# A change to a kernel

A Trainium2 kernel in raw Bass. Each change is traced through the code before it is run; then its result is given, and at the end why.

## The kernel

This version passes the check below. Parts that the changes do not touch are left out, as marked.

~~~python
import concourse.bass as bass
from concourse import mybir
from contextlib import ExitStack
from math import comb as binomial
FP32 = mybir.dt.float32
F32R = mybir.dt.float32r
I32 = mybir.dt.int32
ALU = mybir.AluOpType
ACT = mybir.ActivationFunctionType
AX = mybir.AxisListType
P = 128
STEPS = 8
DT = 1.0 / STEPS
EPS = 1e-5
BABY = 3
LAG = 5
RING = 6
SETS = [[0, 1], [2, 3], [4, 5], [6]]
SLOTS = 256
def build(nc, x, adj, alpha, w, d, fc_w, fc_b, router_w, w1, b1, w2, b2, comb_rows, parted, out):
    B, N, D = x.shape
    E = router_w.shape[0]
    NT = N // P
    GB = 2
    GROUPS = B // GB
    T = NT * GB
# ... lines 27 to 33 left out
    with ctx:
        def sb(name, shape, dt=FP32):
            return ctx.enter_context(nc.sbuf_tensor(name, shape, dt))
        def sem(name):
            return ctx.enter_context(nc.semaphore(name))
        ident = sb("ident", [P, P])
        cols = sb("cols", [P, NT + E + 2 + E])
        A_COL, B1_COL, D_COL, FB_COL, RT_COL = 0, NT, NT + E, NT + E + 1, NT + E + 2
        node = sb("node", [P, 6, NT])
        ones = sb("ones", [P, P], F32R)
        before = sb("before", [P, P], F32R)
# ... lines 45 to 47 left out
        bias = sb("bias", [P, NT, BABY, D])
        w1s = sb("w1s", [P, 2, E, D], F32R)
        w2s = sb("w2s", [P, 2, E, D], F32R)
# ... lines 51 to 58 left out
        xg = sb("xg", [P, NT, GB, D])
# ... lines 60 to 64 left out
        Q = sb("Q", [P, BABY, NT, GB, D])
        y1 = Q[:, 2]
        x1 = Q[:, 0]
        Rp = Q[:, 2].rearrange("p t b c -> p (t b) c")
# ... lines 69 to 76 stand in the diff
        rstd = sb("rstd", [P, 2, T])
        shift = sb("shift", [P, 2, T])
# ... lines 79 to 90 left out
        scs = sb("scs", [P, RING, 2, N], F32R)
        Lns = scs[:, 0:NT, :, :].rearrange("p r s n -> p s r n")
        y2s = scs[:, 0:NT].rearrange("p r s n -> p (r s n)")[:, 0:2 * T * D] \
# ... lines 94 to 104 left out
        comb_out = xg[0:GB * V, 2:4, :, :].rearrange("p t b c -> p (t b c)")
# ... lines 106 to 109 left out
        STREAMS, SET_TILES = [], []
        for members in SETS:
            lo = STREAMS[-1][1] if STREAMS else 0
            SET_TILES.append(2 * len(members) * T * P // SLOTS + E - 1)
            STREAMS.append((lo, lo + SET_TILES[-1]))
        TILES = STREAMS[-1][1]
# ... lines 116 to 128 stand in the diff
        moved = spare[:, T * E:2 * T * E].rearrange("p (t e) -> p t e", e=E)
        full = spare[:, 2 * T * E:3 * T * E]
# ... lines 131 to 144 left out
        where = sb("where", [P, GROUPS - 1, 2, T], I32)
        gate = sb("gate", [P, GROUPS - 1, 2, T])
        z_slots, y_slots, res_rows = parted
# ... lines 148 to 151 left out
        bank = [ctx.enter_context(nc.psum_tensor(f"bank{i}", [P, 512], FP32)) for i in range(8)]
# ... lines 153 to 171 left out
        xg_copied = sem("xg_copied")
# ... lines 173 to 179 left out
        q_mm, q_ready = sem("q_mm"), sem("q_ready")
        y2_hi, y2_lo = sem("y2_hi"), sem("y2_lo")
        y1_mm, y1_add = sem("y1_mm"), sem("y1_add")
        y1_hi, y1_lo = sem("y1_hi"), sem("y1_lo")
        xq_ready = sem("xq_ready")
        h8_mm, x1_add = sem("h8_mm"), sem("x1_add")
        z_ready, res_ready = sem("z_ready"), sem("res_ready")
# ... lines 187 to 199 left out
        zeros_ready, zeroed = sem("zeros_ready"), [sem(f"zeroed{s}") for s in range(len(SETS))]
        before_ready, b2_rows_in = sem("before_ready"), sem("b2_rows_in")
        pads_ready = sem("pads_ready")
        marks_ready, place_mm, place_read = sem("marks_ready"), sem("place_mm"), sem("place_read")
# ... lines 204 to 210 stand in the diff
        w1_ready, w2_ready = sem("w1_ready"), sem("w2_ready")
        tz_mm, tz_hi, tz_lo = sem("tz_mm"), sem("tz_hi"), sem("tz_lo")
        tu_mm, tu_gelu, th_hi, th_lo = sem("tu_mm"), sem("tu_gelu"), sem("th_hi"), sem("th_lo")
        td_mm, ty_half, ty_ready = sem("td_mm"), sem("ty_half"), sem("ty_ready")
# ... lines 215 to 217 left out
        last_add, last_stored = sem("last_add"), sem("last_stored")
# ... lines 219 to 226 left out
        MISC = 7
        TZ_BANK, TU_BANK, TD_BANK = 4, 5, 6
        PIECES = 24
        DENSE = GROUPS + 1
# ... lines 231 to 237 left out
        Z_FIRST = {g: (4, 6, 8, 12) for g in range(GROUPS + 1)}
        for g in (1, 2, 3, 5, 7):
            Z_FIRST[g] = (6, 7, 9, 14)
        Z_FIRST[GROUPS] = (5, 6, 8, None)
        STEPS_AT, LOAD_AT = {}, {}
# ... lines 243 to 249 stand in the diff
                    g, j = g + 1, 0
        for stream, (g, j) in enumerate(STARTS):
            lay(stream, g, j)
        TAIL = max([j for g, j in STEPS_AT if g == GROUPS] + [16]) + 1
        MIX_AT = {place: (n // NT, n % NT) for n, place in enumerate(MIXES)}
        LEFT = [(n // NT, n % NT // 2) for n in range(len(MIXES), NT * SPARSE) if n % 2]
        def tiles_below(count, r):
            return (count - r + 1) // 2
        def pieces(g):
            return range(TAIL) if g == GROUPS else range(PIECES) if g else range(T, PIECES)
# ... lines 260 to 266 stand in the diff
            return bool(late)
        H8_BANK = {g: [2, 3, 0, 1] if shared_banks(g) else [4, 5, 6, 2] for g in range(GROUPS)}
# ... lines 269 to 276 left out
        def _(sp):
# ... lines 278 to 281 left out
            def next_x(g):
                sp.wait_ge(x0_ready, g)
                sp.wait_ge(xg_copied, g)
# ... lines 285 to 290 left out
            for k, src in ((B1_COL, b1), (RT_COL, router_w)):
# ... lines 292 to 303 left out
            def zero(s):
                count = SET_TILES[s]
# ... lines 306 to 314 stand in the diff
                first = SLOTS * (i - STREAMS[s][0])
                sp.dma_start(tile_in[:, i % 3], z_slots[s][first:first + SLOTS, :].rearrange("(k p) c -> p k c", p=P)) \
                    .then_inc(tile_loaded[i % 3], 16)
            def store_tile(i, s):
                sp.wait_ge(ty_ready, i + 1)
                first = SLOTS * (i - STREAMS[s][0])
# ... lines 321 to 327 stand in the diff
                for b in range(GB):
                    if h > 0:
                        sp.wait_ge(out_stored[b], 16 * h)
                    else:
# ... lines 332 to 338 stand in the diff
                sp.dma_start(out_v[h, b], outs[:, b, :, :]).then_inc(out_stored[b], 16)
            for g in range(GROUPS + 1):
                for j in pieces(g):
                    for s, t, u, q in steps(g, j):
                        lo, hi = STREAMS[s]
                        i = t + 2 if t is not None else hi
                        if i < hi:
                            load_tile(i, s)
                        if q is not None:
# ... lines 348 to 355 stand in the diff
                        store(MIX_AT[(g, j)][0], MIX_AT[(g, j)][1] // 2)
                    if g == 0 and j == 18:
# ... lines 358 to 360 left out
                    if g < GROUPS - 2 and j == PIECES - 3:
# ... lines 362 to 364 left out
            def replicate(k, count, b, e):
                first = rep(b * E + e)
                dst = bass.AP(first.tensor, first.offset, [list(first.ap[0]), [N, count], [1, N]])
# ... lines 368 to 381 left out
            for b in range(GB):
                sp.wait_ge(last_add, b + 1)
                sp.dma_start(out_v[SPARSE, b], last_out[:, :, b, :]).then_inc(last_stored, 16)
# ... lines 385 to 388 left out
            for b in range(GB):
                sp.wait_ge(out_stored[b], 16 * SPARSE)
            sp.wait_ge(last_stored, 32)
        @block.gpsimd
        def _(pool):
            nc.gpsimd.memset(ident[:, :], 0.0).then_inc(pool_own, 1)
            nc.gpsimd.memset(outs[:, 0, NT - 1, :], -1.0).then_inc(pool_own, 1)
            pool.wait_ge(pool_own, 1)
            nc.gpsimd.affine_select(out=ident[:, :], in_=ident[:, :], compare_op=ALU.not_equal, fill=1.0,
# ... lines 398 to 409 left out
            def inverse_root(n, g):
                pool.wait_ge(ln_ve[n], g + 1)
                nc.gpsimd.tensor_tensor(rstd[:, n, :], ve[:, n, :], nhalf[:, :], ALU.pow).then_inc(ln_rstd[n], 1)
# ... lines 413 to 422 stand in the diff
                    pool.wait_ge(where_ready[s], SETS[s].index(h) + 1)
                    if h == SETS[s][0]:
                        pool.wait_ge(zeroed[s], 16)
                for t in range(T):
# ... lines 427 to 433 stand in the diff
                    for r in range(2):
                        pool.wait_ge(tile_stored[r], 16 * tiles_below(STREAMS[s][1], r))
# ... lines 436 to 438 left out
                for n in range(first, last):
# ... lines 440 to 443 left out
                    for k in range(2):
                        nc.gpsimd.indirect_dma_start(
                            out=gath[:, i % NT, k, :], out_offset=None,
                            in_=y_slots[s],
                            in_offset=bass.IndirectOffsetOnAxis(ap=where[:, h, k, t * GB + b:t * GB + b + 1], axis=0),
                        ).then_inc(fetched[i % NT], 16)
            inverse_root(0, 0)
# ... lines 451 to 462 stand in the diff
                    spread_rows(g - 1, 0)
        @block.scalar
        def _(act):
            def high(dst, src):
                return nc.scalar.activation(dst, src, ACT.Copy)
            act.wait_ge(cols_ready, 1)
            nc.scalar.activation(node[:, 0, :], cols[:, A_COL:A_COL + NT], ACT.Exp, scale=-1.0).then_inc(sig_exp, 1)
            def scale_x0(g):
                act.wait_ge(ln_rstd[0], 2 * g + 2)
                for t in range(T):
                    last = nc.scalar.activation(x0[:, t // GB, t % GB, :], xn[:, t // GB, t % GB, :], ACT.Identity,
                                                bias=shift[:, 0, t:t + 1], scale=rstd[:, 0, t:t + 1])
                last.then_inc(x0_ready, 1)
            def high_x0(g):
                act.wait_ge(x0_ready, g + 1)
                for b in range(GB):
                    high(x0s[:, 0, :, b], x0[:, :, b]).then_inc(x0_hi, 1)
            def copy_x(g):
                act.wait_ge(x0_ready, g + 1)
                if g > 0:
                    act.wait_ge(xq_ready, g)
                high(xg[:, :, :, :], xn[:, :, :, :]).then_inc(xg_copied, 1)
            def high_x0t(g, b, at=MISC):
                act.wait_ge(x0t_mm, GB * g + b + 1)
                high(GT[:, b, 0, 0, :], bank[at][:, :]).then_inc(x0t_hi, 1)
            def high_gt(g, k, turn):
                act.wait_ge(gt_mm, 2 * GB * g + turn + 1)
                high(GT[:, k // 2, 1 + k % 2, 0, :], bank[GT_BANK[k]][:, :]).then_inc(gt_hi, 1)
            def high_lt(k, tiles=range(NT)):
                for a in tiles:
                    act.wait_ge(lt_mm, NT * k + a + 1)
                    high(LT[:, k, 0, a, :], bank[4 + a][:, :]).then_inc(lt_hi, 1)
            def high_natural(t):
                act.wait_ge(lnat_ready, t + 1)
                high(Lns[:, 0, t], Lnat[:, t, :]).then_inc(lnat_hi, 1)
# ... lines 498 to 518 left out
            high(M[:, 0], SK.rearrange("p (j i) c -> p j i c", i=BABY)).then_inc(m_hi, 1)
            high_lt(2, [1])
            act.wait_ge(w12_in, 32)
            for k in range(2):
                high((w1s, w2s)[k][:, 0], w12_raw[:, k]).then_inc(wsp_hi, 1)
                high_lt(2, [2 + k])
# ... lines 525 to 536 stand in the diff
                act.wait_ge(zt_mm, GB * h + b + 1)
                high(zT[:, 0, b, :], bank[MISC][:, :]).then_inc(zt_hi, 1)
# ... lines 539 to 541 left out
            expert = {}
            def tile_step(stream, t, u, d):
                if t is not None:
                    if t == STREAMS[stream][0]:
# ... lines 546 to 571 stand in the diff
                h = g - 1
                z0, z1, lg, ps = Z_FIRST[g]
                if g > 0:
                    if j == 0 and g < GROUPS:
                        high_x0t(g, 1)
                    if j in (1, 3, 5, 7) and g < GROUPS:
# ... lines 578 to 581 left out
                    if j in (z0, z1):
                        high_z(h, (z0, z1).index(j))
                    if j == lg + 2:
                        route_tanh(h)
                if g == GROUPS:
                    return
                if j in (11, 15):
                    p = (j - 11) // 4
                    act.wait_ge(q_ready, T * g + NT * (p + 1))
                    high(y2s[:, 0, 2 * p:2 * p + 2], Q[:, 2, 2 * p:2 * p + 2]).then_inc(y2_hi, 1)
# ... lines 592 to 595 left out
                if j in (18, 19):
                    for t in (2 * (j - 18), 2 * (j - 18) + 1):
                        act.wait_ge(y1_add, NT * g + t + 1)
                        high(y1s[:, 0, t], y1[:, t]).then_inc(y1_hi, 1)
# ... lines 600 to 608 left out
            def copy_comb():
                act.wait_ge(ct_mm, 1)
                high(comb_out, bank[CT_BANK][0:GB * V, :]).then_inc(ct_copied, 1)
                high(combT, bank[CT_BANK][0:GB * V, :]).then_inc(ct_high, 1)
            def copy_sum(b):
# ... lines 614 to 618 left out
                high(yT[:, :], bank[SUM_BANK[b]][:, :]).then_inc(yt_copied, 1)
            def item_high(i):
# ... lines 621 to 623 left out
                high(scs[:, i % RING, 0, :], scaled[:, i % 3, :]).then_inc(sc_hi, 1)
            for r in range(2):
                act.wait_ge(tile_stored[r], 16 * tiles_below(TILES, r))
            for i in range(ITEMS):
# ... lines 628 to 631 left out
                nc.scalar.activation(hid[:, i % 2, :], bank[UP_BANK[i % 3]][:, :], ACT.Gelu,
                                     bias=cols[:, B1_COL + e:B1_COL + e + 1]).then_inc(gelu_done, 1)
# ... lines 634 to 642 left out
        def _(dve):
            v = nc.vector
            def low(dst, src, hi):
                return v.tensor_tensor(dst, src, hi.bitcast(FP32), ALU.subtract)
            def ln_stats(n, g, src, t):
                v.bn_stats(bn[:, n, t, :], src[:, t // GB, t % GB, :]).then_inc(ln_own[n], 1)
            def ln_var(n, g):
                mean_e, mean_o = bn[:, n, :, 1], bn[:, n, :, 4]
                if g > 0:
                    dve.wait_ge(ln_rstd[n], 2 * g)
                dve.wait_ge(ln_own[n], LN_OWN * g + T)
                v.tensor_tensor(mv[:, n, 1, :], mean_e, mean_o, ALU.subtract)
                v.tensor_tensor(mv[:, n, 2, :], bn[:, n, :, 2], bn[:, n, :, 5], ALU.add)
                v.tensor_tensor(mv[:, n, 0, :], mean_e, mean_o, ALU.add).then_inc(ln_own[n], 1)
                dve.wait_ge(ln_own[n], LN_OWN * g + T + 1)
                v.tensor_tensor(mv[:, n, 1, :], mv[:, n, 1, :], mv[:, n, 1, :], ALU.mult)
                v.tensor_scalar(mv[:, n, 0, :], mv[:, n, 0, :], -0.5, None, ALU.mult)
                v.tensor_scalar(mv[:, n, 2, :], mv[:, n, 2, :], 1.0 / D, EPS, ALU.mult, ALU.add).then_inc(ln_own[n], 1)
                dve.wait_ge(ln_own[n], LN_OWN * g + T + 2)
                v.scalar_tensor_tensor(out=ve[:, n, :], in0=mv[:, n, 1, :], scalar=0.25, in1=mv[:, n, 2, :],
                                       op0=ALU.mult, op1=ALU.add).then_inc(ln_ve[n], 1)
# ... lines 664 to 680 left out
            def low_lt(k, tiles=range(NT)):
                for a in tiles:
                    dve.wait_ge(lt_hi, NT * k + a + 1)
                    low(LT[:, k, 1, a, :], bank[4 + a][:, :], LT[:, k, 0, a, :]).then_inc(lt_lo, 1)
            def low_x0(g, b):
                dve.wait_ge(x0_hi, GB * g + b + 1)
                low(x0s[:, 1, :, b], x0[:, :, b], x0s[:, 0, :, b]).then_inc(x0_lo, 1)
            def low_x0t(g, b, at=MISC):
                dve.wait_ge(x0t_hi, GB * g + b + 1)
                low(GT[:, b, 0, 1, :], bank[at][:, :], GT[:, b, 0, 0, :]).then_inc(x0t_lo, 1)
# ... lines 691 to 699 left out
            v.tensor_copy(cols[:, 0:NT], bank[0][:, 0:NT]).then_inc(cols_ready, 1)
# ... lines 701 to 711 left out
            def low_natural(t):
                dve.wait_ge(lnat_hi, t + 1)
                low(Lns[:, 1, t], Lnat[:, t, :], Lns[:, 0, t]).then_inc(lnat_lo, 1)
# ... lines 715 to 722 left out
            v.tensor_copy(cols[:, NT:], bank[1][:, 2 * P:2 * P + E + 2 + E]).then_inc(cols_ready, 1)
# ... lines 724 to 734 left out
            v.tensor_scalar(ones[:, :], ident[:, :], 0.0, 1.0, ALU.mult, ALU.add).then_inc(ones_ready, 1)
# ... lines 736 to 801 left out
            low(M[:, 1], SK.rearrange("p (j i) c -> p j i c", i=BABY), M[:, 0]).then_inc(m_lo, 1)
# ... lines 803 to 814 left out
            v.tensor_tensor(v2_diag, bank[V2_BANK][:, :].rearrange("p (t c) -> p t c", c=P),
                            ident[:, :].unsqueeze(1).to_broadcast([P, NT, P]), ALU.mult).then_inc(v2_read, 1)
# ... lines 817 to 821 left out
            def low_weights(k):
                dve.wait_ge(wsp_hi, k + 1)
                low((w1s, w2s)[k][:, 1], w12_raw[:, k], (w1s, w2s)[k][:, 0])
            def split_b2():
                dve.wait_ge(b2_in, 16 * 4 * GB)
                step(v.tensor_copy(b2_high.bitcast(F32R), b2_raw[:, 1]))
                step(v.tensor_tensor(b2_high, b2_raw[:, 1], b2_high, ALU.subtract))
                step(v.tensor_copy(b2s[:, :, :], b2_raw[:, 0]))
                v.tensor_tensor(b2s[:, :, :], b2s[:, :, :].bitcast(FP32), b2_high, ALU.add).then_inc(small_ready, 1)
# ... lines 831 to 874 left out
            def place_start(h):
# ... lines 876 to 879 left out
                if n == 0:
                    v.tensor_scalar(place, within, 1.0 / SLOTS, None, ALU.mult)
                    v.tensor_scalar(count[:, now, :], total, 1.0 / SLOTS, None, ALU.mult).then_inc(place_read, 1)
# ... lines 883 to 915 left out
            def place_rows(h):
# ... lines 917 to 919 left out
                v.tensor_scalar(where[:, h, :, :], slot, float(SLOTS), None, ALU.mult).then_inc(where_ready[s], 1)
# ... lines 921 to 949 left out
            def low_z(h, b):
                dve.wait_ge(zt_hi, GB * h + b + 1)
                low(zT[:, 1, b, :], bank[MISC][:, :], zT[:, 0, b, :]).then_inc(zt_lo, 1)
            def low_y2(g, p):
                dve.wait_ge(y2_hi, 2 * g + p + 1)
                low(y2s[:, 1, 2 * p:2 * p + 2], Q[:, 2, 2 * p:2 * p + 2],
                    y2s[:, 0, 2 * p:2 * p + 2]).then_inc(y2_lo, 1)
            def low_y1(g, t):
                dve.wait_ge(y1_hi, NT * g + t + 1)
                low(y1s[:, 1, t], y1[:, t], y1s[:, 0, t]).then_inc(y1_lo, 1)
            def add_y1(g, t):
                dve.wait_ge(y1_mm, NT * g + t + 1)
                v.tensor_tensor(y1[:, t], bank[Y1_BANK[t]][:, 0:W].rearrange("p (b c) -> p b c", c=D),
                                Q[:, 1, t], ALU.add).then_inc(y1_add, 1)
            def add_x1(g, t):
                dve.wait_ge(h8_mm, NT * g + t + 1)
                v.tensor_tensor(x1[:, t], bank[H8_BANK[g][t]][:, 0:W].rearrange("p (b c) -> p b c", c=D),
                                Q[:, 0, t], ALU.add).then_inc(x1_add, 1)
            def x1_stats(g, t):
                dve.wait_ge(x1_add, NT * g + t + 1)
                for b in range(GB):
                    ln_stats(1, g, x1, GB * t + b)
            def add_q(g, i):
# ... lines 973 to 975 left out
                v.tensor_tensor(Q[:, :, t, b, :], src, bias[:, t], ALU.add).then_inc(q_ready, 1)
            def tile_step(stream, t, u, d):
                if d is not None:
                    if d == 0:
                        dve.wait_ge(b2_rows_in, 16)
                    if d == STREAMS[stream][0]:
                        dve.wait_ge(table_ready, stream + 1)
                    e = nc.values_load(table[0:1, d:d + 1], engines=[mybir.EngineType.DVE], min_val=0, max_val=E - 1)
                    dve.wait_ge(td_mm, d + 1)
                    if d >= 2:
                        dve.wait_ge(tile_stored[d % 2], 16 * (d // 2))
                    both = bank[TD_BANK][:, :].rearrange("p (k s c) -> p s k c", k=CH, s=2)
                    v.tensor_tensor(tile_y[:, d % 2], both[:, 0],
                                    b2_rows[:, bass.ds(e, 1), :].to_broadcast([P, CH, D]), ALU.add).then_inc(ty_half, 1)
                if t is not None:
                    dve.wait_ge(tz_hi, t + 1)
                    low(tile_z[:, 1, :], bank[TZ_BANK][:, 0:SLOTS], tile_z[:, 0, :]).then_inc(tz_lo, 1)
                if d is not None:
                    dve.wait_ge(ty_half, d + 1)
# ... lines 995 to 1001 stand in the diff
                if pair % 2 == 0:
# ... lines 1003 to 1016 left out
            def post(g, j):
                h = g - 1
                z0, z1, lg, ps = Z_FIRST[g]
                if g > 0 and g < GROUPS:
                    if j == 0:
                        low_x0t(g, 1)
                    if j in (1, 3, 5, 7):
                        low_gt(g, j // 2, j // 2)
                    if g < SPARSE and j in (4, 6):
                        norm_x_stats(g + 1, j // 2 - 2)
                    if g < SPARSE and j == 7:
# ... lines 1028 to 1035 stand in the diff
                    if j == lg:
                        route_start(h)
                    if j == lg + 1:
                        route_first(h)
                    if j == lg + 2:
                        route_second(h)
                        if g < GROUPS:
                            count_marks(h)
                    if j == lg + 3:
                        if g < GROUPS:
# ... lines 1046 to 1048 left out
                    if ps is not None:
# ... lines 1050 to 1052 left out
                            place_tiles(h)
                        if j == ps + 2:
# ... lines 1055 to 1101 stand in the diff
                    for stream, t, u, d in steps(g, j):
                        tile_step(stream, t, u, d)
                    if (g, j) in MIX_AT:
                        mix(*MIX_AT[(g, j)])
            def scale_item(i):
# ... lines 1107 to 1109 left out
                elif i in REP_ITEMS:
                    dve.wait_ge(rep_in[REP_ITEMS.index(i)], 16)
# ... lines 1112 to 1115 left out
            def item_low(i):
                dve.wait_ge(sc_hi, i + 1)
# ... lines 1118 to 1126 stand in the diff
                    item_low(i - 1)
                if (DENSE, i) in MIX_AT:
# ... lines 1129 to 1132 left out
            for n in range(len(MIXES), NT * SPARSE):
                mix(n // NT, n % NT)
        @block.tensor
        def _(pe):
            def mm3(dst, wh, wl, xh, xl, start, stop):
                pe.matmul(dst, wh, xh, start=start, stop=False)
                pe.matmul(dst, wh, xl, start=False, stop=False)
                return pe.matmul(dst, wl, xh, start=False, stop=stop)
            def nodes_product_tile(k, t):
                b, pw = k // 2, k % 2
                last = mm3(bank[GT_BANK[k]][:, :], x0s[:, 0, t, b, :], x0s[:, 1, t, b, :],
# ... lines 1144 to 1170 left out
            pe.transpose(bank[0][:, 0:NT], alpha_rows[:, :], ident[0:NT, 0:NT]).then_inc(rows_t, 1)
# ... lines 1172 to 1179 left out
            pe.transpose(bank[1][:, 2 * P:2 * P + R], rows[:, :], ident[0:R, 0:R]).then_inc(rows_t, 1)
            pe.wait_ge(w_in, 16)
            pe.transpose(bank[1][:, 0:P], w_raw[:, 0, :], ident[:, :]).then_inc(w_t, 1)
# ... lines 1183 to 1203 left out
            for c in range(BABY):
                times_powers(bank[CREP_BANK[c]], cols[:, FB_COL:FB_COL + 1].to_broadcast([P, P]), c).then_inc(crep_mm, 1)
# ... lines 1206 to 1229 left out
            def horner(src, banks, tiles, t, done):
                for m in tiles:
                    c = slice(t * P, (t + 1) * P)
                    last = mm3(bank[banks[t]][:, 0:W], LT[:, 2, 0, m, c], LT[:, 2, 1, m, c],
# ... lines 1234 to 1236 left out
            def feature_product(g, i):
# ... lines 1238 to 1241 left out
                if i >= 4:
                    pe.wait_ge(q_ready, T * g + i - 3)
                c = slice(t * P, (t + 1) * P)
                for k in range(BABY):
                    last = mm3(bank[GT_BANK[i % 4]][:, 0:BABY * D], GT[:, b, k, 0, c], GT[:, b, k, 1, c],
                               M[:, 0, :, k, :], M[:, 1, :, k, :], k == 0, k == BABY - 1)
                last.then_inc(q_mm, 1)
            def transpose_z(h, b):
                pe.wait_ge(z_ready, GB * h + b + 1)
                if b:
                    pe.wait_ge(zt_lo, GB * h + b)
# ... lines 1253 to 1259 stand in the diff
                for t in range(T):
                    for s in range(2):
                        c = slice((t // GB) * P, (t // GB + 1) * P)
                        last = pe.matmul(bank[MISC][:, t * C:(t + 1) * C], zT[:, s, t % GB, c], rts[:, :],
                                         start=(s == 0), stop=(s == 1))
                last.then_inc(lg_mm, 1)
            def count_rows(h):
# ... lines 1267 to 1270 left out
                pe.matmul(bank[MISC][:, 0:T * E], before[:, :], marks[:, 1:, :], start=True, stop=False)
                pe.matmul(bank[MISC][:, 0:T * E], ones[:, :], every, start=False, stop=True)
                pe.matmul(bank[MISC][:, T * E:T * E + E], ones[:, :], every[:, T - 1, :], start=True, stop=True) \
                    .then_inc(place_mm, 1)
            def tile_step(stream, t, u, d):
                if d is not None:
                    pe.wait_ge(th_lo, d + 1)
                    pe.wait_ge(w2_ready, d + 1)
                    if d >= 1:
                        pe.wait_ge(ty_ready, d)
# ... lines 1281 to 1289 stand in the diff
                    pe.wait_ge(tz_lo, u + 1)
# ... lines 1291 to 1297 stand in the diff
                    if t >= 1:
                        pe.wait_ge(tz_lo, t)
                    for k in range(CH):
                        last = pe.transpose(bank[TZ_BANK][:, k * P:(k + 1) * P], tile_in[:, t % 3, k, :], ident[:, :])
                    last.then_inc(tz_mm, 1)
            def piece(g, j):
                h = g - 1
                z0, z1, lg, ps = Z_FIRST[g]
                if g > 0:
                    if j == 0 and g < GROUPS:
                        pe.wait_ge(x0t_lo, GB * g + 1)
                        transpose_x0(1)
                    if j in (z0, z1):
                        transpose_z(h, (z0, z1).index(j))
# ... lines 1312 to 1315 left out
                if g == GROUPS:
                    return
                if j < T:
# ... lines 1319 to 1321 left out
                    if half == 0 and GT_BANK[k] in H8_BANK[h]:
                        pe.wait_ge(x1_add, NT * h + H8_BANK[h].index(GT_BANK[k]) + 1)
# ... lines 1324 to 1327 left out
                elif j < 20:
# ... lines 1329 to 1331 left out
                    pe.wait_ge(y2_lo, 2 * g + p + 1)
# ... lines 1333 to 1337 left out
                    for t in (2 * (j % 2), 2 * (j % 2) + 1):
                        if p == 0:
                            pe.wait_ge(q_ready, T * g + NT + t + 1)
# ... lines 1341 to 1379 left out
            for s in range(ITEMS + LAG):
# ... lines 1381 to 1395 left out
                if i >= 0:
                    b, e = i // E, i % E
                    pe.wait_ge(sc_lo, i + 1)
                    mm3(bank[SUM_BANK[b]][:, :], w2s[:, 0, e, :], w2s[:, 1, e, :],
                        scs[:, i % RING, 0, :], scs[:, i % RING, 1, :], False, e == E - 1).then_inc(down_mm, 1)
# ... lines 1401 to 1405 left out
def kernel(**inputs):
# ... lines 1407 to 1419 left out
    D = shape[2]
    rows = [SLOTS * (2 * len(members) * 2 * N // SLOTS + E - 1) for members in SETS]
    z_slots = [nc.dram_tensor(f"z_slots{s}", (r, D), _mybir.dt.float32, kind="Internal").ap() for s, r in enumerate(rows)]
    y_slots = [nc.dram_tensor(f"y_slots{s}", (r, D), _mybir.dt.float32, kind="Internal").ap() for s, r in enumerate(rows)]
    res_rows = nc.dram_tensor("res_rows", (B // 2 - 1, 128, N // 128, 2, D), _mybir.dt.float32, kind="Internal").ap()
# ... lines 1425 to 1429 left out
~~~

## The check

Each version is built for the chip and then run in the instruction-level simulator with its race detector on. The run must end, and the outputs must be finite and agree with the reference within bounds. A version can fail by a data race, a semaphore race, a deadlock, NaN or inf, wrong values, a read of memory that it has not written, or a refusal by the build. The simulator fills memory that was never written with NaN and refuses most reads of bytes that still belong to an earlier tile.

## Change 1, to the kernel above

~~~diff
--- before.py
+++ after.py
@@ -69,8 +69,8 @@
         scr = sb("scr", [P, 2, K, D])
         SK = scr[:, 0]
         crep = scr[:, 1]
-        z = scr[:, 0, 0:T, :].rearrange("p (t b) c -> p t b c", b=GB)
-        res = scr[:, 1, 0:T, :].rearrange("p (t b) c -> p t b c", b=GB)
+        z = [scr[:, r, 0:T, :].rearrange("p (t b) c -> p t b c", b=GB) for r in range(2)]
+        res = [z[0] if h == GROUPS - 1 else Q[:, 1] for h in range(GROUPS)]
         bn = sb("bn", [P, 2, T, 6])
         mv = sb("mv", [P, 2, 3, T])
         ve = sb("ve", [P, 2, T])
@@ -116,13 +116,13 @@
         SET_OF = {g: s for s, members in enumerate(SETS) for g in members}
         SPARSE = GROUPS - 1
         CH = SLOTS // P
-        tile_w1 = scs[:, 4].rearrange("p s n -> p (s n)")[:, 0:4 * D].rearrange("p (r s c) -> p r s c", r=2, s=2)
-        tile_w2 = scs[:, 4].rearrange("p s n -> p (s n)")[:, 4 * D:8 * D].rearrange("p (r s c) -> p r s c", r=2, s=2)
-        tile_z = scs[:, 5, 0, :].rearrange("p (s n) -> p s n", s=2)
-        tile_h = scs[:, 5, 1, :].rearrange("p (s n) -> p s n", s=2)
+        tile_w1 = scs[:, 4, 0, 0:2 * D].rearrange("p (s c) -> p s c", s=2)
+        tile_w2 = scs[:, 4, 0, 2 * D:4 * D].rearrange("p (s c) -> p s c", s=2)
+        tile_z = scs[:, 4, 1, :].rearrange("p (s n) -> p s n", s=2)
+        tile_h = scs[:, 5].rearrange("p r (s n) -> p r s n", s=2)
         work_flat = work[:, :, :].rearrange("p r n -> p (r n)")
         tile_in = work_flat[:, 0:3 * SLOTS].rearrange("p (r k c) -> p r k c", r=3, c=D)
-        tile_hid = work_flat[:, 3 * SLOTS:4 * SLOTS]
+        tile_hid = [work_flat[:, r * SLOTS:(r + 1) * SLOTS] for r in (3, 9)]
         tile_y = work_flat[:, 4 * SLOTS:6 * SLOTS].rearrange("p (r k c) -> p r k c", r=2, c=D)
         spare = work_flat[:, 6 * SLOTS:]
         place = spare[:, 0:T * E].rearrange("p (t e) -> p t e", e=E)
@@ -204,7 +204,7 @@
         where_ready = [sem(f"where_ready{s}") for s in range(len(SETS))]
         table_ready = sem("table_ready")
         gate_ready = sem("gate_ready")
-        spread = [sem(f"spread{s}") for s in range(len(SETS))]
+        spread = [sem(f"spread{h}") for h in range(GROUPS - 1)]
         res_stored = sem("res_stored")
         tile_loaded = [sem(f"tile_loaded{r}") for r in range(3)]
         tile_stored = [sem(f"tile_stored{r}") for r in range(2)]
@@ -243,7 +243,7 @@
         def lay(stream, g, j):
             lo, hi = STREAMS[stream]
             LOAD_AT[(g, j - 2) if j >= 2 else (g - 1, PIECES + j - 2)] = stream
-            for n in range(hi - lo + 2):
+            for n in range(hi - lo + 3):
                 STEPS_AT.setdefault((g, j), []).append((stream, n))
                 j += 1
                 if j == PIECES and g < GROUPS:
@@ -260,7 +260,7 @@
         def steps(g, j):
             for stream, n in STEPS_AT.get((g, j), []):
                 lo, hi = STREAMS[stream]
-                t, u, d = lo + n, lo + n - 1, lo + n - 2
+                t, u, d = lo + n, lo + n - 1, lo + n - 3
                 yield stream, t if t < hi else None, u if lo <= u < hi else None, d if lo <= d else None
         def shared_banks(g):
             late = [j for k, j in STEPS_AT if k == g and j >= 17] + [j for k, j in STEPS_AT if k == g + 1 and j < 3]
@@ -306,9 +306,9 @@
                 nothing = gath[:, 0, :, :].rearrange("p k c -> p (k c)").unsqueeze(1).to_broadcast([P, count, SLOTS])
                 sp.wait_ge(zeros_ready, 1)
                 sp.dma_start(z_slots[s].rearrange("(p q r) c -> p q (r c)", p=P, r=SLOTS // P), nothing).then_inc(zeroed[s], 16)
-            def keep_residual(h):
-                sp.wait_ge(res_ready, h + 1)
-                sp.dma_start(res_rows[h], res).then_inc(res_stored, 16)
+            def keep_residual(h, b):
+                sp.wait_ge(res_ready, GB * h + b + 1)
+                sp.dma_start(res_rows[h][:, :, b, :], res[h][:, :, b, :]).then_inc(res_stored, 16)
             def load_tile(i, s):
                 if i >= 3:
                     sp.wait_ge(tz_mm, i - 2)
@@ -321,7 +321,8 @@
                 sp.dma_start(y_slots[s][first:first + SLOTS, :].rearrange("(k p) c -> p k c", p=P), tile_y[:, i % 2]) \
                     .then_inc(tile_stored[i % 2], 16)
             def first_tiles(s):
-                sp.wait_ge(spread[s], 2 * 16 * T * len(SETS[s]))
+                for h in SETS[s]:
+                    sp.wait_ge(spread[h], 2 * 16 * T)
                 for k in range(2):
                     load_tile(STREAMS[s][0] + k, s)
             def fetch_residual(h):
@@ -332,7 +333,7 @@
                         sp.wait_ge(v2_read, 1)
                         sp.wait_ge(small_ready, 1)
                     if b == 0:
-                        sp.wait_ge(res_stored, 16 * h + 16)
+                        sp.wait_ge(res_stored, 32 * h + 32)
                     sp.dma_start(outs[:, b, :, :], res_rows[h][:, :, b, :]).then_inc(res_in[b], 16)
             def store(h, b):
                 sp.wait_ge(mixed, NT * h + 2 * b + 2)
@@ -348,8 +349,8 @@
                             store_tile(q, s)
                     if (g, j) in LOAD_AT:
                         first_tiles(LOAD_AT[(g, j)])
-                    if g >= 1 and j == Z_FIRST[g][1] + 1 and g < GROUPS:
-                        keep_residual(g - 1)
+                    if 1 <= g < GROUPS and j in Z_FIRST[g][0:2]:
+                        keep_residual(g - 1, Z_FIRST[g].index(j))
                     if (g, j) in RES_AT:
                         fetch_residual(RES_AT[(g, j)])
                     if (g, j) in MIX_AT and MIX_AT[(g, j)][1] % 2:
@@ -413,10 +414,12 @@
                 pool.wait_ge(ln_rstd[n], 2 * g + 1)
                 nc.gpsimd.tensor_tensor(shift[:, n, :], mv[:, n, 0, :], rstd[:, n, :], ALU.mult).then_inc(ln_rstd[n], 1)
             def residual(h):
-                pool.wait_ge(z_ready, GB * h + GB)
-                if h >= 1:
-                    pool.wait_ge(res_stored, 16 * h)
-                nc.gpsimd.tensor_tensor(res, x1, z, ALU.add).then_inc(res_ready, 1)
+                if h == SPARSE:
+                    pool.wait_ge(spread[h - 1], 2 * 16 * T)
+                for b in range(GB):
+                    pool.wait_ge(z_ready, GB * h + b + 1)
+                    nc.gpsimd.tensor_tensor(res[h][:, :, b, :], x1[:, :, b, :], z[h % 2][:, :, b, :],
+                                            ALU.add).then_inc(res_ready, 1)
             def spread_rows(h, k):
                 s = SET_OF[h]
                 if k == 0:
@@ -427,7 +430,7 @@
                     nc.gpsimd.indirect_dma_start(
                         out=z_slots[s],
                         out_offset=bass.IndirectOffsetOnAxis(ap=where[:, h, k, t:t + 1], axis=0),
-                        in_=z[:, t // GB, t % GB, :], in_offset=None).then_inc(spread[s], 16)
+                        in_=z[h % 2][:, t // GB, t % GB, :], in_offset=None).then_inc(spread[h], 16)
             def fetch_rows(h, first, last):
                 s = SET_OF[h]
                 if first == 0:
@@ -451,12 +454,14 @@
             for g in range(GROUPS + 1):
                 if g >= 1:
                     inverse_root(1, g - 1)
-                if g >= 2:
-                    spread_rows(g - 2, 1)
-                if g >= 1:
+                if 1 <= g < GROUPS:
                     residual(g - 1)
                 if g + 1 < GROUPS:
                     inverse_root(0, g + 1)
+                if g >= 2:
+                    spread_rows(g - 2, 1)
+                if g == GROUPS:
+                    residual(g - 1)
                 for h, first, last in FETCH.get(g, ()):
                     fetch_rows(h, first, last)
                 if 1 <= g <= SPARSE:
@@ -525,12 +530,11 @@
             def scale_z(h, b):
                 if b == 0:
                     act.wait_ge(ln_rstd[1], 2 * h + 2)
-                    if h >= 1:
-                        s = SET_OF[h - 1]
-                        act.wait_ge(spread[s], 2 * 16 * T * (SETS[s].index(h - 1) + 1))
+                    if h >= 2:
+                        act.wait_ge(spread[h - 2], 2 * 16 * T)
                 for t in range(NT):
                     i = GB * t + b
-                    last = nc.scalar.activation(z[:, t, b, :], x1[:, t, b, :], ACT.Identity,
+                    last = nc.scalar.activation(z[h % 2][:, t, b, :], x1[:, t, b, :], ACT.Identity,
                                                 bias=shift[:, 1, i:i + 1], scale=rstd[:, 1, i:i + 1])
                 last.then_inc(z_ready, 1)
             def high_z(h, b):
@@ -546,26 +550,30 @@
                         act.wait_ge(table_ready, stream + 1)
                     expert[t] = nc.values_load(table[0:1, t:t + 1], engines=[mybir.EngineType.Activation],
                                                min_val=0, max_val=E - 1)
-                    if t >= 2:
-                        act.wait_ge(tu_mm, t - 1)
-                    nc.scalar.activation(tile_w1[:, t % 2], w1s[:, :, bass.ds(expert[t], 1), :]
+                if u is not None:
+                    act.wait_ge(tu_mm, u + 1)
+                    if u >= 2:
+                        act.wait_ge(th_lo, u - 1)
+                    nc.scalar.activation(tile_hid[u % 2], bank[TU_BANK][:, 0:SLOTS], ACT.Gelu,
+                                         bias=cols[:, bass.ds(expert[u] + B1_COL, 1)]).then_inc(tu_gelu, 1)
+                if t is not None:
+                    if t >= 1:
+                        act.wait_ge(tu_mm, t)
+                    nc.scalar.activation(tile_w1, w1s[:, :, bass.ds(expert[t], 1), :]
                                          .rearrange("p s o c -> p s (o c)").bitcast(FP32),
                                          ACT.Copy).then_inc(w1_ready, 1)
-                if u is not None:
-                    act.wait_ge(tu_mm, u + 1)
-                    if u >= 1:
-                        act.wait_ge(th_lo, u)
-                    nc.scalar.activation(tile_hid, bank[TU_BANK][:, 0:SLOTS], ACT.Gelu,
-                                         bias=cols[:, bass.ds(expert[u] + B1_COL, 1)]).then_inc(tu_gelu, 1)
                 if t is not None:
                     act.wait_ge(tz_mm, t + 1)
                     high(tile_z[:, 0, :], bank[TZ_BANK][:, 0:SLOTS]).then_inc(tz_hi, 1)
                 if u is not None:
                     act.wait_ge(tu_gelu, u + 1)
-                    high(tile_h[:, 0, :], tile_hid).then_inc(th_hi, 1)
-                    if u >= 2:
-                        act.wait_ge(td_mm, u - 1)
-                    nc.scalar.activation(tile_w2[:, u % 2], w2s[:, :, bass.ds(expert[u], 1), :]
+                    high(tile_h[:, u % 2, 0, :], tile_hid[u % 2]).then_inc(th_hi, 1)
+                lo, hi = STREAMS[stream]
+                w = lo if d is None and u == lo + 1 else d + 1 if d is not None and d + 1 < hi else None
+                if w is not None:
+                    if w >= 1:
+                        act.wait_ge(td_mm, w)
+                    nc.scalar.activation(tile_w2, w2s[:, :, bass.ds(expert[w], 1), :]
                                          .rearrange("p s o c -> p s (o c)").bitcast(FP32),
                                          ACT.Copy).then_inc(w2_ready, 1)
             def post(g, j):
@@ -995,7 +1003,7 @@
                     v.tensor_tensor(tile_y[:, d % 2], tile_y[:, d % 2], both[:, 1], ALU.add).then_inc(ty_ready, 1)
                 if u is not None:
                     dve.wait_ge(th_hi, u + 1)
-                    low(tile_h[:, 1, :], tile_hid, tile_h[:, 0, :]).then_inc(th_lo, 1)
+                    low(tile_h[:, u % 2, 1, :], tile_hid[u % 2], tile_h[:, u % 2, 0, :]).then_inc(th_lo, 1)
             def mix(h, pair):
                 if pair == 0:
                     dve.wait_ge(gate_ready, h + 1)
@@ -1028,8 +1036,48 @@
                         ln_var(0, g + 1)
                 if g < GROUPS and T <= j < 2 * T:
                     if j == T and g > 0:
-                        dve.wait_ge(res_ready, g)
+                        dve.wait_ge(res_stored, 32 * g)
                     add_q(g, j - T)
+                if g < GROUPS:
+                    if g == 0 and j in (9, 11):
+                        low_weights((j - 9) // 2)
+                    if g == 0 and j == 16:
+                        split_b2()
+                    if j == 13:
+                        low_y2(g, 0)
+                    if j == 16:
+                        low_y2(g, 1)
+                    if g < SPARSE and j in (14, 15):
+                        low_x0(g + 1, j - 14)
+                    if j == 17:
+                        dve.wait_ge(xg_copied, g + 1)
+                        dve.wait_ge(q_ready, T * g + T)
+                        v.tensor_tensor(Q[:, 0], Q[:, 0], xg[:, :, :, :], ALU.add).then_inc(xq_ready, 1)
+                    if j == 18:
+                        dve.wait_ge(y2_lo, 2 * g + 2)
+                        add_y1(g, 0)
+                        add_y1(g, 1)
+                        low_y1(g, 0)
+                    if j == 19:
+                        add_y1(g, 2)
+                        low_y1(g, 1)
+                        add_y1(g, 3)
+                        low_y1(g, 2)
+                        low_y1(g, 3)
+                    if j == 20 and g < SPARSE:
+                        low_x0t(g + 1, 0)
+                    if j == 22:
+                        dve.wait_ge(xq_ready, g + 1)
+                        add_x1(g, 0)
+                        add_x1(g, 1)
+                        x1_stats(g, 0)
+                    if j == 23:
+                        add_x1(g, 2)
+                        x1_stats(g, 1)
+                        add_x1(g, 3)
+                        x1_stats(g, 2)
+                        x1_stats(g, 3)
+                        ln_var(1, g)
                 if g > 0:
                     if j in (z0, z1):
                         low_z(h, (z0, z1).index(j))
@@ -1055,47 +1103,6 @@
                             place_rows(h)
                         if j == ps + 3:
                             place_table(h)
-                if g == GROUPS:
-                    return
-                if g == 0 and j in (9, 11):
-                    low_weights((j - 9) // 2)
-                if g == 0 and j == 16:
-                    split_b2()
-                if j == 13:
-                    low_y2(g, 0)
-                if j == 16:
-                    low_y2(g, 1)
-                if g < SPARSE and j in (14, 15):
-                    low_x0(g + 1, j - 14)
-                if j == 17:
-                    dve.wait_ge(xg_copied, g + 1)
-                    dve.wait_ge(q_ready, T * g + T)
-                    v.tensor_tensor(Q[:, 0], Q[:, 0], xg[:, :, :, :], ALU.add).then_inc(xq_ready, 1)
-                if j == 18:
-                    dve.wait_ge(y2_lo, 2 * g + 2)
-                    add_y1(g, 0)
-                    add_y1(g, 1)
-                    low_y1(g, 0)
-                if j == 19:
-                    add_y1(g, 2)
-                    low_y1(g, 1)
-                    add_y1(g, 3)
-                    low_y1(g, 2)
-                    low_y1(g, 3)
-                if j == 20 and g < SPARSE:
-                    low_x0t(g + 1, 0)
-                if j == 22:
-                    dve.wait_ge(xq_ready, g + 1)
-                    add_x1(g, 0)
-                    add_x1(g, 1)
-                    x1_stats(g, 0)
-                if j == 23:
-                    add_x1(g, 2)
-                    x1_stats(g, 1)
-                    add_x1(g, 3)
-                    x1_stats(g, 2)
-                    x1_stats(g, 3)
-                    ln_var(1, g)
             for g in range(GROUPS + 1):
                 for j in pieces(g):
                     post(g, j)
@@ -1118,9 +1125,9 @@
                 low(scs[:, i % RING, 1, :], scaled[:, i % 3, :], scs[:, i % RING, 0, :]).then_inc(sc_lo, 1)
             def add_last(b):
                 dve.wait_ge(ot_mm, b + 1)
-                dve.wait_ge(res_ready, GROUPS)
+                dve.wait_ge(res_ready, GB * SPARSE + b + 1)
                 v.tensor_tensor(last_out[:, :, b, :], bank[OT_BANK[b]][:, :].rearrange("p (t c) -> p t c", c=D),
-                                res[:, :, b, :], ALU.add).then_inc(last_add, 1)
+                                res[SPARSE][:, :, b, :], ALU.add).then_inc(last_add, 1)
             for i in range(ITEMS):
                 scale_item(i)
                 if i >= 1:
@@ -1253,7 +1260,7 @@
                 elif h < SPARSE:
                     pe.wait_ge(x0t_lo, GB * (h + 1) + GB)
                 for t in range(NT):
-                    last = pe.transpose(bank[MISC][:, t * P:(t + 1) * P], z[:, t, b, :], ident[:, :])
+                    last = pe.transpose(bank[MISC][:, t * P:(t + 1) * P], z[h % 2][:, t, b, :], ident[:, :])
                 last.then_inc(zt_mm, 1)
             def logits(h):
                 pe.wait_ge(zt_lo, GB * h + GB)
@@ -1281,9 +1288,9 @@
                     for k in range(CH):
                         c = slice(k * P, (k + 1) * P)
                         o = 2 * D * k
-                        pe.matmul(bank[TD_BANK][:, o:o + 2 * D], tile_h[:, 0, c],
-                                  tile_w2[:, d % 2].rearrange("p s c -> p (s c)"), start=True, stop=False)
-                        last = pe.matmul(bank[TD_BANK][:, o:o + D], tile_h[:, 1, c], tile_w2[:, d % 2, 0, :],
+                        pe.matmul(bank[TD_BANK][:, o:o + 2 * D], tile_h[:, d % 2, 0, c],
+                                  tile_w2.rearrange("p s c -> p (s c)"), start=True, stop=False)
+                        last = pe.matmul(bank[TD_BANK][:, o:o + D], tile_h[:, d % 2, 1, c], tile_w2[:, 0, :],
                                          start=False, stop=True)
                     last.then_inc(td_mm, 1)
                 if u is not None:
@@ -1291,7 +1298,7 @@
                     pe.wait_ge(w1_ready, u + 1)
                     if u >= 1:
                         pe.wait_ge(tu_gelu, u)
-                    mm3(bank[TU_BANK][:, 0:SLOTS], tile_w1[:, u % 2, 0, :], tile_w1[:, u % 2, 1, :],
+                    mm3(bank[TU_BANK][:, 0:SLOTS], tile_w1[:, 0, :], tile_w1[:, 1, :],
                         tile_z[:, 0, :], tile_z[:, 1, :], True, True).then_inc(tu_mm, 1)
                 if t is not None:
                     pe.wait_ge(tile_loaded[t % 3], 16 * (t // 3) + 16)
~~~

### Trace

1. The hunks, in order.
- `z` becomes two buffers, `scr[:, 0]` and `scr[:, 1]`. `res[h]` is `Q[:, 1]`, and `z[0]` for the last group.
- `tile_w1` and `tile_w2` shrink to one copy each, in `scs[:, 4, 0]`. `tile_z` moves to `scs[:, 4, 1]`, `tile_h` gets two slots in `scs[:, 5]`, and `tile_hid` gets two at `work_flat` slots 3 and 9.
- `spread` is one semaphore per group.
- `lay` gives one more step, and `d = lo + n - 3`.
- `keep_residual` is per half, so `res_stored` counts 32 a group.
- `first_tiles` and `fetch_residual` get new counts.
- Pool: `residual` is split by b, and `spread_rows(g-2, 1)` moves after `inverse_root(0, g+1)`.
- ACT: `scale_z` waits for `spread[h-2]`; `tile_step` is reordered, with weight copy `w`.
- DVE: `low` uses the new slots, `add_q` waits `res_stored`, the group block moves ahead of the z/route/place block, and `add_last` has a new count.
- PE: the new indices.

2. Sizes. `SETS` holds groups 0..6, so SPARSE = 7 and GROUPS = 8. The four `p` pieces and the bank widths fit NT = 4, T = 8, N = 512, D = 128. In `scs[:, 4, 0]` w1 takes 0:256 and w2 256:512. `tile_z` takes 2×256 in `scs[:, 4, 1]`, and `tile_h` takes 2×2×256 in `scs[:, 5]`. None overlap.

3. Does w2 hold the right expert? At n = 2, u = lo+1 and d is None, so w = lo. At n = 3, d = lo and w = lo+1 after `td_mm >= lo+1`. PE runs d = lo at n = 3 after `w2_ready >= lo+1`, set at n = 2. At d = hi-1, w is None. Each tile gets exactly one copy, in order. For lo = 0 no wait is needed. The last n = hi-lo+2 gives d = hi-1, so every tile is stored.

4. Can single `tile_w1` or `tile_z` be overwritten early? ACT waits `tu_mm >= t`, meaning u = t-1 has finished, before the w1 copy; the `tile_z` write comes after it on the same queue. PE's u waits `w1_ready >= u+1`, met by the previous piece. For t = 0 there is no reader. DVE's low half waits `tz_hi`. Closed.

5. `tile_h[u % 2]` is rewritten while d = u-2 may be reading. ACT's `high` follows `act.wait_ge(tu_mm, u + 1)`. PE issues d = u-2 before u in the same piece, and the Trainium skill's TensorE page says that matmuls complete in program order. Thus `tu_mm` at u+1 implies that d is done. `tile_hid[u % 2]` has `th_lo >= u-1`, i.e. tile u-2 lowered. Both close.

6. Can a cycle arise inside a piece? PE's d needs `th_lo >= d+1` (DVE, two pieces back), `w2_ready` (ACT, one piece back) and `ty_ready >= d` (DVE, one back). PE's u needs `tz_lo >= u+1` and `tu_gelu >= u`, both one back. ACT's w copy waits this piece's d. No cycle. If two streams meet with offset `hi-lo`, the older one is listed first and the order still holds.

7. The second hid slot, `work_flat[2304:2560]`, is `spare[768:1024]`. The printed users are `place`, `moved` and `full` to `3*T*E`; the rest of `spare` and the size of `work` are left out. Nothing printed overlaps if E is 8 (192 elements).

8. z double buffering. `scale_z(h)` writes `z[h % 2]`, last used by h-2. `spread[h-2] >= 2*16*8 = 256` is the full count: 2 k × 8 DMAs × 16. PE's transposes of h-2 precede those DMAs through zT, logits, place and `where_ready`. Pool's residual(h-2) ended before `res_ready`, then `res_stored`, then DVE's `add_q(h-1)`, which x1 of h depends on. `z[1]` over `crep` is first written at h = 1, later than the former `res` write there.

9. `res[h] = Q[:, 1]`. Is an earlier value still needed? `add_y1(h)` reads `Q[:, 1]` before `y1_add`, and x1 and z_ready follow from it. The next writer is `add_q(h+1, 0)` at j = 8, behind `res_stored >= 32*g`, the sum of all 2g DMAs; SP issues them at z0 and z1, at most j = 7. For g = 1, 32 = 2×16. Since this wait precedes the next group's residual, a later DMA cannot fill the count. `fetch_residual` waits `32*h + 32`, which matches.

10. The last residual. h = 7 writes `z[0]`, while its own z is `z[1]`. It waits `spread[6] >= 256`; at g = 8 `spread_rows(6, 1)` is issued first, so no self-block. Old readers of `z[0]` (PE transpose of 6, residual 6) are ordered as in step 8. `add_last` waits 15 and 16, and 8×2 = 16 increments exist.

11. Pool move. At g = 3, `spread_rows(1, 1)` now follows `inverse_root(0, 4)`, whose `ln_ve[0]` comes from DVE's piece 7. SP's `first_tiles(0)` waits for that spread. Could DVE need stream 0 before piece 7? Only if a start lies at j = 6 or lower in g = 3 or 5; `STARTS` is left out. Residual(g-1) runs before it, so SP's `keep_residual` needs only z, and a load blocked at j0 < 6 is released by DVE's piece 7, unless that early start exists. At g = 7 and 8 `inverse_root(0, ...)` is skipped. Nothing printed makes the cycle.

12. DVE move. Within one piece only the order changes. At j = 16 and 17 `low_y2` and the xg add precede `place_rows` and `place_table`. Their suppliers, ACT's y2 high and `xg_copied`, need no place result of the same piece, and PE's place work waits on marks from pieces before. At j = 6, 7 the moved block does nothing. The `g < GROUPS` guard replaces the return.

13. Later `d`: does a fixed `MIXES` or `FETCH` place come too soon? Tile stores shift one piece; `fetch_rows` waits on `tile_stored` totals, so data is safe, and only a mix placed directly at the stream's end would lock. Those tables are left out. `TAIL` and `shared_banks` recompute from `STEPS_AT`.

14. Weighing. The printed lines close every new buffer reuse. The riskiest new access is the rewrite of `tile_h[u % 2]`, closed by `act.wait_ge(tu_mm, u + 1)` with d issued ahead of u. The remaining doubt is a deadlock from the later spread against an unseen start, or an overlap in `spare`. The forecast is a pass.

Verdict before the run: it passes the check (chance of passing: 70 in 100).

### Result

The version passed the check.

## Why change 1 passed

A near version failed with a semaphore race:

~~~text
SemaphoreRace: Activation (I-1637) waits for semaphore $218 spread0 >= 256, which can be met by Pool (I-601) (incremented it to 16), Pool (I-604) (incremented it to 32), Pool (I-607) (incremented it to 48), Pool (I-610) (incremented it to 64), Pool (I-613) (incremented it to 80), Pool (I-616) (incremented it to 96), Pool (I-619) (incremented it to 112), Pool (I-622) (incremented it to 128), Pool (I-637) (incremented it to 144), Pool (I-640) (incremented it to 160), Pool (I-643) (incremented it to 176), Pool (I-646) (incremented it to 192), Pool (I-649) (incremented it to 208), Pool (I-652) (incremented it to 224), Pool (I-655) (incremented it to 240), Pool (I-658) (incremented it to 256) and [cut]
~~~

From that version to this one:

~~~diff
--- before.py
+++ after.py
@@ -205,5 +205,5 @@
         table_ready = sem("table_ready")
         gate_ready = sem("gate_ready")
-        spread = [sem(f"spread{s}") for s in range(len(SETS))]
+        spread = [sem(f"spread{h}") for h in range(GROUPS - 1)]
         res_stored = sem("res_stored")
         tile_loaded = [sem(f"tile_loaded{r}") for r in range(3)]
@@ -322,5 +322,6 @@
                     .then_inc(tile_stored[i % 2], 16)
             def first_tiles(s):
-                sp.wait_ge(spread[s], 2 * 16 * T * len(SETS[s]))
+                for h in SETS[s]:
+                    sp.wait_ge(spread[h], 2 * 16 * T)
                 for k in range(2):
                     load_tile(STREAMS[s][0] + k, s)
@@ -415,6 +416,5 @@
             def residual(h):
                 if h == SPARSE:
-                    s = SET_OF[h - 1]
-                    pool.wait_ge(spread[s], 2 * 16 * T * len(SETS[s]))
+                    pool.wait_ge(spread[h - 1], 2 * 16 * T)
                 for b in range(GB):
                     pool.wait_ge(z_ready, GB * h + b + 1)
@@ -431,5 +431,5 @@
                         out=z_slots[s],
                         out_offset=bass.IndirectOffsetOnAxis(ap=where[:, h, k, t:t + 1], axis=0),
-                        in_=z[h % 2][:, t // GB, t % GB, :], in_offset=None).then_inc(spread[s], 16)
+                        in_=z[h % 2][:, t // GB, t % GB, :], in_offset=None).then_inc(spread[h], 16)
             def fetch_rows(h, first, last):
                 s = SET_OF[h]
@@ -532,6 +532,5 @@
                     act.wait_ge(ln_rstd[1], 2 * h + 2)
                     if h >= 2:
-                        s = SET_OF[h - 2]
-                        act.wait_ge(spread[s], 2 * 16 * T * (SETS[s].index(h - 2) + 1))
+                        act.wait_ge(spread[h - 2], 2 * 16 * T)
                 for t in range(NT):
                     i = GB * t + b
~~~

The weak place is `scale_z(h)`, which rewrites `z[h % 2]` once group h-2's scatters have read it. With two z buffers, group 1 can scatter while group 0's scatters are still in flight. Here `.then_inc(spread[h], 16)` gives each group its own semaphore. 2 × 8 × 16 = 256 is everything it ever receives, so `act.wait_ge(spread[h - 2], 2 * 16 * T)` can be met only when all 16 DMAs of that group are done.

In the near version both groups of set 0 incremented `spread[s]`. The message has Activation waiting for spread0 >= 256 and lists sixteen Pool DMAs reaching 256, then more that are cut. The cut ones are likely group 1's `spread_rows(1, 0)`, issued at g = 2 after `spread_rows(0, 1)`. Their increments could fill the count while a group 0 scatter was still reading `z[0]`.

The kernel before change 1 shared the semaphore safely. Its single z made `scale_z(h)` wait for all of group h-1's increments before h's z existed, so none of h's scatters could be in flight.

The rule comes from the message, and the Trainium skill's DMA page agrees: two in-flight DMAs sharing a semaphore can pass a wait before the first has landed. A chip run of either version: not run.

The trace in hindsight. The forecast was right. Step 8 decided it: 2 × 8 × 16 = 256 is the whole count of `spread[h-2]`, and the per-group name leaves no other increment. It checked the total but did not ask whether group h-1 could be in flight, the danger that the near version shows. Step 9 asked exactly that of `res_stored`, and step 10 counted 8 × 2 = 16 for `add_last`; both recount correctly. Step 7 (`spare`, E), step 11 (`STARTS`) and step 13 (`MIXES`, `FETCH`) rested on left-out lines. The pass settles in the simulator that no deadlock follows from the later spread or the later `d`, and that no overlap in `spare` was detected.

To carry over. When a buffer scattered by DMAs is doubled, check whether two groups' DMAs can now be in flight on one semaphore: a wait for the older group's count needs a semaphore that the newer group does not increment, or an order that keeps the newer DMAs back.
